# A change to a kernel

A Trainium2 kernel in raw Bass. Each change is traced through the code before it is run; then its result is given, and at the end why.

## The inputs

From the reference program:

~~~python
kernel_name = 'mk_metaformer_d1_conv_nchw256_r4_5e6be4'
~~~

The reference program's inputs, by name, type and shape:

~~~text
x: float32 [8, 64, 16, 16]
L0_conv_w_qkv: float32 [192, 64]
L0_conv_w_dw: float32 [192, 1, 5, 5]
L0_conv_w_pw: float32 [24, 8, 8]
L0_conv_w_proj: float32 [64, 128]
L0_conv_bn_gamma: float32 [64]
L0_conv_bn_beta: float32 [64]
L0_conv_bn_mean: float32 [64]
L0_conv_bn_var: float32 [64]
L0_ffn_Wg: float32 [64, 8]
L0_ffn_bg: float32 [8]
L0_ffn_W1: float32 [8, 64, 256]
L0_ffn_b1: float32 [8, 256]
L0_ffn_W2: float32 [8, 256, 64]
L0_ffn_b2: float32 [8, 64]
~~~

## The kernel

This version passes the check below. Parts that the changes do not touch are left out, as marked.

~~~python
from contextlib import ExitStack
import concourse.bass as bass
from concourse import mybir
import numpy as np
F32 = mybir.dt.float32
F32R = mybir.dt.float32r
ALU = mybir.AluOpType
ACT = mybir.ActivationFunctionType
AX = mybir.AxisListType
B, C, H, W = 8, 64, 16, 16
N = H * W
G, I = 24, 8
QKV = G * I
DY = DX = 5
PAD = DY // 2
HEADS = 16
HD = HEADS * I
HH = HD // 2
KW = HH + 1
NW = HD + HEADS
E, HID, KC = 8, 256, 2
PAIRS = B // 2
PARTS = 2
OF_PART = PAIRS // PARTS
TILES = 4
PT = TILES * 128
LN_C_EPS, LN_T_EPS, BN_EPS, ATT_EPS = 1e-6, 1e-5, 1e-5, 1e-15
C_HEAD = 0
# ... lines 29 to 49 stand in the diff
        def sb(name, shape, dt=F32):
            return ctx.enter_context(nc.sbuf_tensor(name, shape, dt))
        def sem(name):
            return ctx.enter_context(nc.semaphore(name))
        X = sb("X", [128, 4 * N])
# ... lines 55 to 62 stand in the diff
        WARM = sb("WARM", [128, 128])
        WP = sb("WP", [128, C])
        VEC = sb("VEC", [128, 4 * C + E])
# ... lines 66 to 70 left out
        INV = sb("INV", [128, 2, C])
        BIAS = sb("BIAS", [128, C])
        HALF = sb("HALF", [128, C])
        EULER = sb("EULER", [128, 16])
# ... lines 75 to 87 stand in the diff
        VAR1 = sb("VAR1", [128, 4, 16])
        DEV1 = sb("DEV1", [128, 16])
# ... lines 90 to 96 stand in the diff
        KR = sb("KR", [128, PAIRS, 4, HD])
        VM = sb("VM", [128, PAIRS, 2, 4, 2, KW])
        KV = sb("KV", [128, 2, 2, NW])
        DEN = sb("DEN", [128, 2, TILES, HEADS])
        SM = sb("SM", [128, PAIRS, 2, TILES])
        XS = sb("XS", [128, PAIRS, PT], F32R)
# ... lines 103 to 118 stand in the diff
        X2 = late(8, 2, C)
        XC2 = late(2, TILES, C)
        XHL = late(2, TILES, 2, C)
# ... lines 122 to 128 stand in the diff
                else hidden_more[:, slot - IN_MS, :]
        WH = W1[:, 0:2 * PT].rearrange("p (k t) -> p k t", k=2)
        outs = XP[:, :].rearrange("p (s n) -> p s n", s=PAIRS)
        PAR = CST[:, C_PAR:C_PAR + 2]
        PS = ctx.enter_context(nc.psum_tensor("PS", [128, 8, 512], F32))
# ... lines 134 to 146 stand in the diff
        TOKEN_BANK = 5
        GATE_BANKS = 1, 4
        QUAD = 4
        WEIGHTED, ADDED_BY_POOL = 6, 4
        x_in, dw_in = [sem("x_in_0"), sem("x_in_1")], sem("dw_in")
        cst_in, sel_in, pw_in, wq_in = sem("cst_in"), sem("sel_in"), sem("pw_in"), sem("wq_in")
        ones_made, ident_made, centre_made = sem("ones_made"), sem("ident_made"), sem("centre_made")
        vec_in, w1_in, w2_in = sem("vec_in"), sem("w1_in"), sem("w2_in")
# ... lines 155 to 174 stand in the diff
        a_filled, a_read = ([sem(f"a_{k}{s}") for s in range(PAIRS)] for k in ("filled", "read"))
        b_filled, b_read = ([sem(f"b_{k}{s}") for s in range(PAIRS)] for k in ("filled", "read"))
        A_KV, A_NUM, A_ATTT, A_XT = 1, 2, 3, 4
        B_QT, B_NUM, B_PROJ = 1, 2, 3
        gate_ready, gate_read = sem("gate_ready"), sem("gate_read")
        gap_ready, exp_ready, wdn_ready = sem("gap_ready"), sem("exp_ready"), sem("wdn_ready")
        turned, wt_read, tokens_read, wt_out = sem("turned"), sem("wt_read"), sem("tokens_read"), sem("wt_out")
        wb_in = [[sem(f"wb_in_{slot}{ep}") for ep in range(E // 2)] for slot in range(2)]
        h_ready, gelu_done, w2_done, y_read = sem("h_ready"), sem("gelu_done"), sem("w2_done"), sem("y_read")
        out_ready, stored, added = sem("out_ready"), sem("stored"), sem("added")
        wh_in, weighted, biased = sem("wh_in"), sem("weighted"), sem("biased")
        v_chain = sem("v_chain")
        def in_token_order(k, first, last):
            pixels = slice(first, last)
            return (XP[:, 512 * k:512 * k + 512].rearrange("p (r q t) -> p r q t", q=4, r=4)[:, pixels],
                    X[:, 512 * k:512 * k + 512].rearrange("p (t q r) -> p r q t", q=4, r=4)[:, pixels])
        def pixel(j, rows):
# ... lines 192 to 219 stand in the diff
        def _(sp):
            sp.dma_start(X[:, 0:2 * N], x[:, 0:2 * N]).then_inc(x_in[0], 16)
            sp.dma_start(X[:, 2 * N:4 * N], x[:, 2 * N:4 * N]).then_inc(x_in[1], 16)
            for h in range(2):
                sp.dma_start(WQ[C * h:C * h + C, :], w_qkv).then_inc(wq_in, 16)
            sp.dma_start(PW[:, :, :].rearrange("p g o -> p (g o)"),
                         w_pw.unsqueeze(0).broadcast_to([W, I, QKV])).then_inc(pw_in, 16)
            sp.dma_start(CST[:, :], consts).then_inc(cst_in, 16)
            sp.dma_start(VEC[:, :], vectors.unsqueeze(0).broadcast_to([128, 4 * C + E])).then_inc(vec_in, 16)
            sp.dma_start(WP[:, :], w_proj).then_inc(wp_in, 16)
# ... lines 230 to 242 left out
            def spread_weights(s):
# ... lines 244 to 246 left out
                for first, last in parts:
                    for b in range(2):
# ... lines 249 to 251 left out
                        i.then_inc(wb_in[s % 2][first], 16)
            def spread_over_hidden():
                sp.wait_ge(w_low, 3)
                for k in range(2):
                    sp.dma_start(WH[:, k, :].rearrange("p (b n) -> p b n", b=2),
                                 spread[PAIRS - 1].rearrange("(b e) n -> e b n", b=2)[WEIGHTED + k].unsqueeze(0)
                                 .broadcast_to([128, 2, N])).then_inc(wh_in, 16)
# ... lines 259 to 272 left out
            sp.wait_ge(stored, 16 * PAIRS)
        @block.gpsimd
        def _(pool):
            pool.memset(WARM[:, :], 0.0).then_inc(warm_set, 1)
            pool.memset(IDT[:, :], 1.0).then_inc(ones_made, 1)
# ... lines 278 to 287 left out
                               fill=1.0 - 1.0 / C, base=0, channel_multiplier=-1).then_inc(centre_made, 1)
            pool.memset(EPS1[:, :], LN_C_EPS).then_inc(pads_set, 1)
            pool.memset(HALF[:, :], -0.5).then_inc(pads_set, 1)
# ... lines 291 to 296 stand in the diff
                pool.tensor_copy(*in_token_order(k, 2 - k, 3 - k)).then_inc(xp_p, 1)
# ... lines 298 to 312 stand in the diff
            def exponential(part):
                tiles = SOFTMAX_PARTS[part]
# ... lines 315 to 324 left out
            for e in range(ADDED_BY_POOL):
                pool.wait_ge(y_read, E * s + e + 1)
                if e >= 1:
                    pool.wait_ge(added, e)
# ... lines 329 to 399 stand in the diff
                    act.wait_ge(b_filled[s - 2], B_NUM)
                for b in range(2):
                    i = act.activation(
                        QT[:, s % 2, b, :].rearrange("p (y q r) -> p r q y", q=4, r=4),
                        PS[:, CHAIN_BANK[s] + 1, :].rearrange("p (r q b y) -> p b r q y", r=4, q=4, b=2)[:, b],
                        ACT.Relu)
                i.then_inc(b_read[s], 1)
            def copy_attt(s):
# ... lines 408 to 410 left out
                act.activation(ATTT[:, s % 2, :], PS[:, CHAIN_BANK[s], :], ACT.Copy).then_inc(a_read[s], 1)
            def square_xc(s):
# ... lines 413 to 415 left out
                act.activation(SQ2[:, s % 2, :, 0:C], XC2[:, s % 2], ACT.Square, scale=C ** -0.5).then_inc(sq2_ready, 1)
            def copy_xs(s):
                act.wait_ge(a_filled[s], A_XT)
                act.activation(XS[:, s, :], PS[:, CHAIN_BANK[s], :], ACT.Copy).then_inc(a_read[s], 1)
            def read_tokens(s):
# ... lines 421 to 424 left out
                act.activation(outs[:, s, :], PS[:, TOKEN_BANK, 0:N], ACT.Copy).then_inc(tokens_read, 1)
            def gelu(s, e):
                for k in range(KC * e, KC * e + KC):
                    n = KC * E * s + k
                    act.wait_ge(h_ready, n + 1)
                    if n >= HRING:
# ... lines 431 to 448 stand in the diff
            square_xc(0)
            copy_attt(1)
# ... lines 451 to 478 left out
        def _(dve):
            chain = [0]
            def link(i):
# ... lines 482 to 489 stand in the diff
            def statistics(k):
                for jp in (2 * k, 2 * k + 1):
                    dve.wait_ge(tokens_up, jp + 1)
                    for n in range(4):
# ... lines 494 to 503 stand in the diff
            dve.wait_ge(stats_done, 2)
            dve.tensor_tensor(VAR1[:, 0, :], STATS[:, :, 1], STATS[:, :, 4], ALU.subtract)
            link(dve.tensor_tensor(VAR1[:, 1, :], STATS[:, :, 2], STATS[:, :, 5], ALU.add))
            link(dve.scalar_tensor_tensor(out=VAR1[:, 2, :], in0=VAR1[:, 0, :], scalar=0.25, in1=VAR1[:, 0, :],
                                          op0=ALU.mult, op1=ALU.mult))
            dve.scalar_tensor_tensor(out=VAR1[:, 3, :], in0=VAR1[:, 1, :], scalar=1.0 / C, in1=VAR1[:, 2, :],
                                     op0=ALU.mult, op1=ALU.add).then_inc(var_ready, 1)
# ... lines 511 to 515 left out
            link(dve.scalar_tensor_tensor(out=NWT[:, 2, :], in0=NWT[:, 1, :], scalar=-0.5, in1=NWT[:, 0, :],
                                          op0=ALU.mult, op1=ALU.mult))
            dve.scalar_tensor_tensor(out=R1[:, :, :].rearrange("p j h -> p (j h)"), in0=NWT[:, 2, :], scalar=1.5,
                                     in1=NWT[:, 0, :], op0=ALU.add, op1=ALU.mult).then_inc(r1_ready, 1)
            dve.wait_ge(r1_ready, 1)
            def scale_qkv(j):
# ... lines 522 to 583 stand in the diff
                    dve.wait_ge(b_filled[s - 2], B_NUM)
                kv = PS[:, CHAIN_BANK[s], 0:2 * KW].rearrange("p (b v) -> p b v", b=2)
                own = CST[:, C_HEAD:C_HEAD + HEADS].unsqueeze(1)
                for half in range(2):
                    rows, heads = slice(HH * half, HH * half + HH), slice(8 * half, 8 * half + 8)
# ... lines 589 to 591 left out
                dve.tensor_tensor(KV[:, s % 2, :, HD:NW], kv[:, :, HH:KW].broadcast_to([128, 2, HEADS]),
                                  own.broadcast_to([128, 2, HEADS]), ALU.mult).then_inc(a_read[s], 1)
# ... lines 594 to 617 left out
            def whole(s):
                dve.tensor_tensor(X2[:, 2 * s:2 * s + 2].rearrange("p h b c -> p b h c"),
                                  projected(s)[:, 0].rearrange("p (b h) c -> p b h c", b=2),
                                  XB[:, 0, TILES * s:TILES * s + TILES, :].rearrange("p (b h) c -> p b h c", b=2),
                                  ALU.add).then_inc(b_read[s], 1)
            def variance(s):
                dve.wait_ge(sq2_ready, s + 1)
                dve.tensor_reduce(SM[:, s, 0, :], SQ2[:, s % 2], AX.X, ALU.add).then_inc(v2_ready, 1)
            def scale(s):
# ... lines 627 to 630 left out
                dve.tensor_tensor(XHL[:, s % 2, :, 0, :].bitcast(F32R), XC2[:, s % 2],
                                  SM[:, s, 1, :].unsqueeze(2).broadcast_to([128, TILES, C]), ALU.mult).then_inc(hi_ready, 1)
# ... lines 633 to 639 left out
            def read_gates(part):
# ... lines 641 to 644 left out
                of = PS[:, GATE_BANKS[part], 0:2 * E * count].rearrange("p (t k e) -> p k t e", k=2, e=E)
                link(dve.tensor_tensor(logits, of[:, 0], VEC[:, 4 * C:4 * C + E].unsqueeze(1)
                                       .broadcast_to([128, count, E]), ALU.add))
                dve.tensor_tensor(logits, of[:, 1], logits, ALU.add).then_inc(gate_read, 1)
                dve.wait_ge(gate_read, part + 1)
            def gaps(part):
# ... lines 651 to 654 left out
                dve.tensor_tensor(GAP[:, 0, tiles], LARGEST[:, tiles, 1], LARGEST[:, tiles, 0],
                                  ALU.subtract).then_inc(gap_ready, 1)
# ... lines 657 to 666 left out
            def softmax(part):
                tiles, pairs = SOFTMAX_PARTS[part], slice(OF_PART * part, OF_PART * (part + 1))
# ... lines 669 to 682 left out
            def combine(s, ep):
# ... lines 684 to 692 left out
                def weigh(e):
                    bank, at, end = y_part(s, e)
# ... lines 695 to 716 left out
            def add_biases():
                s = PAIRS - 1
                dve.wait_ge(tokens_read, PAIRS)
                for first in (0, 2):
                    dve.wait_ge(wb_in[s % 2][first], 32 * (s // 2 + 1))
# ... lines 722 to 728 left out
            def weigh_last(e):
# ... lines 730 to 735 left out
                bank, at, end = y_part(s, e)
# ... lines 737 to 739 left out
            def finish():
                s = PAIRS - 1
                dve.wait_ge(added, ADDED_BY_POOL)
                for e in range(ADDED_BY_POOL, WEIGHTED):
                    dve.wait_ge(y_read, E * s + e + 1)
                    link(dve.tensor_tensor(outs[:, s, :], outs[:, s, :], WY[:, e % 4, :], ALU.add))
                dve.wait_ge(w2_done, E * PAIRS)
                bank, at, end = y_part(s, WEIGHTED)
                dve.tensor_tensor(outs[:, s, :], PS[:, bank, at:end], outs[:, s, :], ALU.add).then_inc(out_ready, 1)
# ... lines 749 to 761 stand in the diff
            attend(0)
            read_kv(2)
# ... lines 764 to 808 left out
        def _(pe):
            def mm(bank, cols, lhsT, rhs, start, stop, parts=128):
                return pe.matmul(PS[0:parts, bank, cols[0]:cols[1]], lhsT, rhs, start=start, stop=stop)
# ... lines 812 to 825 left out
            def turn_tokens(k):
                pe.wait_ge(xp_v, k + 1)
                for j in range(4 * k, 4 * k + 4):
# ... lines 829 to 832 left out
                    i = pe.transpose(PS[:, STATS_BANKS[j // 2], 128 * (j % 2):128 * (j % 2) + 128],
                                     pixel(j, slice(0, 128)), IDT[:, :])
                    if j % 2 == 1:
                        i.then_inc(tokens_up, 1)
            def centre_weights():
# ... lines 838 to 850 stand in the diff
                    for h in (0, 1) if j % 2 == 0 else (1, 0):
                        rows = slice(C * h, C * h + C)
                        i = mm(QKV_BANKS[jp][h], (QKV * (j % 2), QKV * (j % 2) + QKV),
                               pixel(j, rows), WQC[rows, :], True, True)
                i.then_inc(qkv_ready, 1)
            pe.wait_ge(ident_made, 1)
            turn_tokens(0)
# ... lines 858 to 912 stand in the diff
                        i = pe.matmul(PS[rows, CHAIN_BANK[s], 0:2 * KW], KR[:, s, r, rows],
# ... lines 914 to 919 stand in the diff
            def num(s):
                pe.wait_ge(a_read[s], A_KV)
                pe.wait_ge(b_read[s], B_QT)
                for t in range(TILES):
                    i = mm(CHAIN_BANK[s] + t // 2, (NW * (t % 2), NW * (t % 2) + NW),
# ... lines 925 to 934 left out
            def proj(s):
                pe.wait_ge(a_read[s], A_ATTT)
                pe.wait_ge(wps_ready, 1)
# ... lines 938 to 947 left out
            def gate(part):
                pairs = range(OF_PART * part, OF_PART * (part + 1))
# ... lines 950 to 954 left out
                for s in pairs:
                    for t in range(TILES):
                        at = 2 * E * (TILES * (s - pairs[0]) + t)
# ... lines 958 to 960 left out
            def tokens(s):
                if s == 0:
                    pe.wait_ge(b_read[PAIRS - 1], B_PROJ)
# ... lines 964 to 990 left out
            def second_layer(s, e):
                pe.wait_ge(gelu_done, KC * (E * s + e) + KC)
                bank, at, end = y_part(s, e)
                if s == PAIRS - 1:
                    if bank in Y_BANKS:
                        pe.wait_ge(y_read, E * s - 4 + 2 * Y_BANKS.index(bank))
                    elif bank == TOKEN_BANK:
                        pe.wait_ge(tokens_read, PAIRS)
                    else:
                        pe.wait_ge(gelu_done, KC * E * PAIRS - 4 + LAST_Y_BANKS.index(bank) - 4 + 1)
# ... lines 1001 to 1013 left out
                for k, b in ((0, 0), (0, 1), (1, 1), (1, 0)):
                    i = pe.matmul(PS[C * b:C * b + C, bank, at:end],
# ... lines 1016 to 1028 stand in the diff
            attt(0)
            qt(2)
            qt(3)
# ... lines 1032 to 1081 left out
def kernel(x, L0_conv_w_qkv, L0_conv_w_dw, L0_conv_w_pw, L0_conv_w_proj, L0_conv_bn_gamma, L0_conv_bn_beta,
# ... lines 1083 to 1087 left out
    consts, select = constants()
    w_dw = a(L0_conv_w_dw).reshape(G, I, DY, DX).transpose(3, 1, 0, 2).reshape(DX * I, G * DY)
# ... lines 1090 to 1112 left out
~~~

## The check

Each version is built for the chip and then run in the instruction-level simulator with its race detector on. The run must end, and the outputs must be finite and agree with the reference within bounds. A version can fail by a data race, a semaphore race, a deadlock, NaN or inf, wrong values, a read of memory that it has not written, or a refusal by the build. The simulator fills memory that was never written with NaN and refuses most reads of bytes that still belong to an earlier tile. The race detector takes semaphore waits and drains, with what follows from them, as order. Queue order serves between TensorE's matmuls and transposes, except in the row-tile case below; on another engine it does not order a compute instruction's write after an earlier compute instruction's read, whatever the distance. It also counts as data races, when nothing orders them, two engines on one PSUM bank and 32-partition quadrant, reads included; two matmuls from different row tiles of one tiling mode into one bank and quadrant; and two Pool instructions in which different Q7 cores both read or both write the same 16 partitions, the cores being counted from each operand's start partition. A wait on an engine's compute instruction covers its earlier compute instructions. Most reads of SBUF or PSUM bytes last written under another tensor's name are refused, padding included.

## Change 1, to the kernel above

~~~diff
--- before.py
+++ after.py
@@ -29,21 +29,22 @@
 C_PAR = C_HEAD + HEADS
 C_IOTA = C_PAR + 2
 C_END = C_IOTA + E
-SELW = (2 * W - 1) * I
 LOW = 64
+SPAN = 11
+BLOCK = 4
+SHIFTS, FIRST_SHIFT, PADDED = 8, -2, 12
+LATE_SIZE = 6400
 def constants():
     c = np.zeros((128, C_END), np.float32)
     p = np.arange(128)
     c[:, C_HEAD:C_HEAD + HEADS] = (p // I)[:, None] == np.arange(HEADS)
     c[:, C_PAR:C_PAR + 2] = ((p // H) % 2)[:, None] == np.arange(2)
     c[:, C_IOTA:C_IOTA + E] = np.arange(E)
-    s = np.zeros((DX, I, 2 * W - 1, I), np.float32)
+    s = np.zeros((DX, I, SPAN, I), np.float32)
     for dx in range(DX):
         for i in range(I):
-            s[dx, i, dx - PAD + W - 1, i] = 1
-    both = np.zeros((LOW + DX * I, SELW), np.float32)
-    both[0:DX * I] = both[LOW:] = s.reshape(DX * I, SELW)
-    return c, both
+            s[dx, i, dx + 3, i] = 1
+    return c, s.reshape(DX * I, SPAN * I)
 def build(nc, x, w_qkv, w_dw, w_pw, w_proj, vectors, wg, w1, b1, w2, b2, consts, select, out):
     ctx = ExitStack()
     with ctx:
@@ -55,8 +56,8 @@
         CEN = sb("CEN", [128, 128])
         IDT = sb("IDT", [128, 128])
         CST = sb("CST", [128, C_END])
-        SELF = sb("SELF", [LOW + DX * I, SELW])
-        WDF = sb("WDF", [LOW + DX * I, G * DY])
+        SEL = sb("SEL", [DX * I, SPAN * I])
+        WD = sb("WD", [DX * I, G * DY])
         PW = sb("PW", [128, G, I])
         WQ = sb("WQ", [128, QKV])
         WQC = sb("WQC", [128, QKV])
@@ -75,13 +76,13 @@
         EPS1 = sb("EPS1", [128, 1])
         WPS = sb("WPS", [128, 2, C])
         WPM = sb("WPM", [128, 1])
-        SEL = sb("SEL", [LOW + DX * I, SELW], F32R)
-        WD = sb("WD", [LOW + DX * I, G * DY], F32R)
         WGS = sb("WGS", [128, 2, E], F32R)
         WT = sb("WT", [2 * OF_PART * E, PARTS, N])
         W1H, W1L = sb("W1H", [128, E * HID], F32R), sb("W1L", [128, E * HID], F32R)
-        RS = sb("RS", [128, G, DY, W])
-        BAND = sb("BAND", [128, G * DY * 128])
+        PWQ = sb("PWQ", [128, 3, 2, I])
+        RS = sb("RS", [128, SHIFTS, 2 * 3 * DY])
+        BANDS = sb("BANDS", [128, 3 * 2 * DY, PADDED * I])
+        LATE = sb("LATE", [128, LATE_SIZE])
         XP = sb("XP", [128, 4 * N])
         WY = sb("WY", [128, 4, N])
         STATS = sb("STATS", [128, 16, 6])
@@ -90,7 +91,10 @@
         NWT = sb("NWT", [128, 3, 16])
         R1 = sb("R1", [128, 8, 2])
         MS = sb("MS", [128, 16, 3 * HD])
-        QP = sb("QP", [128, G, H * B])
+        MSQ = sb("MSQ", [128, PAIRS, 3, 8, BLOCK, I])
+        HEADWISE = sb("HEADWISE", [128, 2, 3 * 8 * 128])
+        QP = HEADWISE[:, 0, :].rearrange("p (q g t) -> p q g t", q=3, g=2)
+        CV = HEADWISE[:, 1, :].rearrange("p (n r t) -> p n r t", n=3, r=4)
         XB = sb("XB", [128, 2, 16, C])
         XBM = sb("XBM", [128, 16])
         SQ2 = sb("SQ2", [128, 2, TILES, C + 1])
@@ -103,16 +107,17 @@
         PLACE = sb("PLACE", [128, 16, E], mybir.dt.uint32)
         GAP = sb("GAP", [128, 5, 16])
         WDN = sb("WDN", [128, 2, PAIRS, 2, E])
-        band = BAND[:, :].rearrange("p (g d m) -> p g d m", g=G, d=DY)
         taken = [0]
         def late(*dims):
             first = taken[0]
             taken[0] += int(np.prod(dims))
-            assert taken[0] <= G * DY * 128
+            assert taken[0] <= LATE_SIZE
             names = " ".join("abcde"[:len(dims)])
-            return BAND[:, first:taken[0]].rearrange(f"p ({names}) -> p {names}", **dict(zip("abcde", dims)))
+            return LATE[:, first:taken[0]].rearrange(f"p ({names}) -> p {names}", **dict(zip("abcde", dims)))
         HRING, IN_MS = 16, 12
-        hidden_more = late(HRING - IN_MS, PT)
+        over = HEADWISE[:, :, :].rearrange("p k t -> p (k t)")
+        hidden_more = over[:, 0:(HRING - IN_MS) * PT].rearrange("p (a b) -> p a b", b=PT)
+        WB = over[:, (HRING - IN_MS) * PT:(HRING - IN_MS) * PT + 2 * E * N].rearrange("p (a b c) -> p a b c", a=2, b=E)
         QT = late(2, 2, N)
         ATT = late(2, TILES, HD)
         ATTT = late(2, PT)
@@ -122,7 +127,6 @@
         LOGITS = late(16, E)
         LARGEST = late(16, E)
         ONEHOT = late(2, 16, E)
-        WB = late(2, E, N)
         def hidden(n):
             slot = n % HRING
             return MS[:, :, :].rearrange("p j c -> p (j c)")[:, PT * slot:PT * slot + PT] if slot < IN_MS \
@@ -134,13 +138,12 @@
         SOFTMAX_PARTS = slice(0, OF_PART * TILES), slice(OF_PART * TILES, PAIRS * TILES)
         STATS_BANKS, WQC_BANK, WARM_BANK = (0, 1, 6, 2), 7, 7
         WARM_UPS, TILE_BANKS = 3, (7, 5)
-        RS_BANKS = (3, 4, 5, 7)
+        RS_BANK = 3
         XT_BANKS = (3, 4)
         QKV_BANKS = (0, 1), (2, 6), (3, 4), (5, 7)
-        SCALED_V, SCALED_S = 8, 8
-        ON_POOL = 2
-        CONV_RING = (5, 6, 7, 0)
-        LAST_BANKS = (1, 0, 2)
+        TURNED_BANKS = (0, 1), (2, 6), (3, 4)
+        CONV_BANKS = (5, 7, 0, 1), (2, 6, 3, 4), (5, 7, 0, 1)
+        BACK_BANKS = (5, 7), (2, 6), (3, 4)
         CHAIN_BANK = (6, 0, 2, 4)
         H_FEW, H_MANY, FEW = (6, 7), (0, 1, 6, 7), 6
         Y_BANKS, LAST_Y_BANKS = (2, 3, 4), (2, 3, 4, 5, 6, 7, 0, 1)
@@ -155,20 +158,20 @@
         b1_in, b2_in, wp_in = sem("b1_in"), sem("b2_in"), sem("wp_in")
         warm_set = sem("warm_set")
         pads_set = sem("pads_set")
-        sel_high, wd_split = sem("sel_high"), sem("wd_split")
+        pwq_made, zeros_set = sem("pwq_made"), sem("zeros_set")
         rs_ready, rs_copied = sem("rs_ready"), sem("rs_copied")
         tokens_up, stats_done = sem("tokens_up"), sem("stats_done")
         wqc_ready, wqc_copied = sem("wqc_ready"), sem("wqc_copied")
         xp_v, xp_s, xp_p = sem("xp_v"), sem("xp_s"), sem("xp_p")
         var_ready, dev1_ready, r1_ready = sem("var_ready"), sem("dev1_ready"), sem("r1_ready")
         qkv_ready, scaled_v, scaled_s = sem("qkv_ready"), sem("scaled_v"), sem("scaled_s")
-        qp_first, qp_ready = sem("qp_first"), sem("qp_ready")
-        band_v, band_s, band_p = sem("band_v"), sem("band_s"), sem("band_p")
-        conv_ready, conv_moved = sem("conv_ready"), sem("conv_moved")
+        heads_turned, qp_v, qp_s = sem("heads_turned"), sem("qp_v"), sem("qp_s")
+        band_p, conv_ready, cv_v, cv_s = sem("band_p"), sem("conv_ready"), sem("cv_v"), sem("cv_s")
+        back_turned, q_first, q_v, q_s = sem("back_turned"), sem("q_first"), sem("q_v"), sem("q_s")
         xt_ready, xb_ready = sem("xt_ready"), sem("xb_ready")
         bn_guarded, inv_ready, wps_ready = sem("bn_guarded"), sem("inv_ready"), sem("wps_ready")
         w_high, w_low = sem("w_high"), sem("w_low")
-        ones_set, k_ready, v_ready, v_more = sem("ones_set"), sem("k_ready"), sem("v_ready"), sem("v_more")
+        ones_set, k_ready, v_more = sem("ones_set"), sem("k_ready"), sem("v_more")
         sq2_wanted, sq2_ready = sem("sq2_wanted"), sem("sq2_ready")
         v2_ready, r2_ready = sem("v2_ready"), sem("r2_ready")
         xh_ready, hi_ready = sem("xh_ready"), sem("hi_ready")
@@ -192,28 +195,31 @@
             return XP[rows, 128 * j:128 * j + 128]
         def qkv_heads(j, h):
             pair, xr = divmod(j, 4)
-            return (MS[:, 4 * (2 * h + pair) + xr, 0:3 * HD].rearrange("p (q h i) -> p h q i", q=3, i=I)[:, 0:8],
+            return (MSQ[:, 2 * h + pair, :, :, xr, :].rearrange("p q h i -> p h q i"),
                     PS[:, QKV_BANKS[j // 2][h], QKV * (j % 2):QKV * (j % 2) + QKV]
                     .rearrange("p (h q i) -> p h q i", q=3, i=I))
-        def head(h):
-            return MS[:, :, :].rearrange("p j (q h i) -> p h q j i", q=3, i=I)[:, h]
+        def first_half(s, q):
+            return MSQ[:, s, q].rearrange("p h x i -> p x h i")
         def h_bank(n):
             return H_FEW[n % 2] if n < FEW else H_MANY[(n - FEW) % 4]
         def h_before(n):
             return max((m for m in range(n) if h_bank(m) == h_bank(n)), default=None)
-        def quarter_rs(k):
-            return (RS[:, :, :, 4 * k:4 * k + 4].rearrange("p g d x -> p (g d) x"),
-                    PS[:, RS_BANKS[k], 0:480].rearrange("p (x m) -> p m x", x=4))
-        def masked_v(s, half, b):
-            return (VM[:, s, half, :, b, 0:HH], MS[:, 4 * s:4 * s + 4, 2 * HD + HH * half:2 * HD + HH * half + HH],
-                    PAR[:, b:b + 1])
+        def both_halves(n, k):
+            return PS[:, BACK_BANKS[n][k], :].rearrange("p (f x c) -> p f x c", f=2, x=4)
+        def second_half(n, s):
+            half, k = divmod(s, 2)
+            return both_halves(n, k)[:, half]
+        def masked_v(s, b):
+            return (VM[:, s, 0, :, b, 0:HH].rearrange("p x (h i) -> p x h i", h=8), first_half(s, 2), PAR[:, b:b + 1])
         def y_part(s, e):
             bank, at = (LAST_Y_BANKS[min(e, WEIGHTED)], 0) if s == PAIRS - 1 else (Y_BANKS[(E * s + e) // 2 % 3], N * (e % 2))
             return bank, at, at + N
-        def band_factors(g):
-            return (band[:, g].rearrange("p d (x o) -> p (d x) o", o=I),
-                    RS[:, g].rearrange("p d x -> p (d x)").unsqueeze(2).broadcast_to([128, DY * W, I]),
-                    PW[:, g, :].unsqueeze(1).broadcast_to([128, DY * W, I]))
+        def band_factors(q, g):
+            return (BANDS[:, DY * (2 * q + g):DY * (2 * q + g) + DY, 2 * I:2 * I + SHIFTS * I]
+                    .rearrange("p d (x o) -> p d x o", o=I),
+                    RS[:, :, 3 * DY * g + DY * q:3 * DY * g + DY * q + DY].rearrange("p x d -> p d x").unsqueeze(3)
+                    .broadcast_to([128, DY, SHIFTS, I]),
+                    PWQ[:, q, g, :].unsqueeze(1).unsqueeze(1).broadcast_to([128, DY, SHIFTS, I]))
         spread = nc.dram_tensor("spread_dram", (PAIRS, 2 * E, N), F32, kind="Internal").ap()
         block = ctx.enter_context(nc.Block())
         @block.sync
@@ -291,6 +297,8 @@
             pool.memset(EULER[:, :], float(np.e)).then_inc(pads_set, 1)
             pool.memset(SQ2[:, :, :, C:C + 1], LN_T_EPS).then_inc(pads_set, 1)
             pool.memset(KV[:, :, :, :], 0.0).then_inc(pads_set, 1)
+            pool.memset(BANDS[:, :, 0:2 * I], 0.0).then_inc(zeros_set, 1)
+            pool.memset(BANDS[:, :, (PADDED - 2) * I:PADDED * I], 0.0).then_inc(zeros_set, 1)
             pool.wait_ge(pads_set, 5)
             for k in range(2):
                 pool.wait_ge(x_in[k], 16)
@@ -298,15 +306,27 @@
             pool.wait_ge(cst_in, 16)
             pool.tensor_copy(VM[:, :, :, :, :, HH].rearrange("p s h r b -> p (s h r) b"),
                              PAR.unsqueeze(1).broadcast_to([128, 8 * PAIRS, 2])).then_inc(ones_set, 1)
-            pool.wait_ge(rs_copied, 4)
             pool.wait_ge(pw_in, 16)
-            for g in range(ON_POOL):
-                pool.tensor_tensor(*band_factors(g), ALU.mult).then_inc(band_p, 1)
+            pool.wait_ge(ones_set, 1)
+            for r in range(4):
+                rows = slice(32 * r, 32 * r + 32)
+                pool.tensor_copy(PWQ[rows, :, :, :], PW[rows].rearrange("p (g r q) o -> p r q g o", g=2, r=4)[:, r])\
+                    .then_inc(pwq_made, 1)
+            pool.wait_ge(pwq_made, 4)
+            pool.wait_ge(rs_copied, 1)
+            for n in range(3):
+                for g in range(2):
+                    pool.tensor_tensor(*band_factors(2 - n, g), ALU.mult).then_inc(band_p, 1)
             pool.wait_ge(vec_in, 16)
             pool.tensor_scalar(INV[:, 0, :], VEC[:, 3 * C:4 * C], BN_EPS, None, ALU.add).then_inc(bn_guarded, 1)
             pool.wait_ge(bn_guarded, 1)
             pool.tensor_tensor(INV[:, 1, 0:C // 2], INV[:, 0, 0:C // 2], HALF[:, 0:C // 2], ALU.pow).then_inc(inv_ready, 1)
             pool.tensor_tensor(INV[:, 1, C // 2:C], INV[:, 0, C // 2:C], HALF[:, C // 2:C], ALU.pow).then_inc(inv_ready, 1)
+            pool.wait_ge(scaled_v, 8)
+            pool.wait_ge(scaled_s, 8)
+            for s in range(PAIRS):
+                pool.tensor_copy(MS[:, 4 * s:4 * s + 4, 0:HH].rearrange("p x (h i) -> p x h i", h=8), first_half(s, 0))\
+                    .then_inc(q_first, 1)
             def deviation(s):
                 pool.wait_ge(v2_ready, s + 1)
                 pool.tensor_tensor(SM[:, s, 1, :], SM[:, s, 0, :], HALF[:, 0:TILES], ALU.pow).then_inc(r2_ready, 1)
@@ -329,71 +349,67 @@
                 pool.tensor_tensor(outs[:, s, :], outs[:, s, :], WY[:, e % 4, :], ALU.add).then_inc(added, 1)
         @block.scalar
         def _(act):
-            act.dma_start(WDF[:, :], w_dw).then_inc(dw_in, 16)
-            act.dma_start(SELF[:, :], select).then_inc(sel_in, 16)
+            act.dma_start(WD[:, :], w_dw[0:DX * I, :]).then_inc(dw_in, 16)
+            act.dma_start(SEL[:, :], select).then_inc(sel_in, 16)
             act.preload_act_table(ACT.Sqrt)
             act.wait_ge(x_in[0], 16)
             act.activation(*in_token_order(0, 3, 4), ACT.Copy).then_inc(xp_s, 1)
             act.wait_ge(x_in[1], 16)
             act.activation(*in_token_order(1, 2, 4), ACT.Copy).then_inc(xp_s, 1)
-            act.wait_ge(sel_in, 16)
-            act.activation(SEL[:, :], SELF[:, :], ACT.Copy).then_inc(sel_high, 1)
             def scale_qkv(j, h):
                 act.wait_ge(qkv_ready, j // 2 + 1)
                 to, of = qkv_heads(j, h)
                 act.activation(to, of, ACT.Copy, scale=R1[:, j, h:h + 1]).then_inc(scaled_s, 1)
-            def copy_rs(k):
-                act.wait_ge(rs_ready, k + 1)
-                act.activation(*quarter_rs(k), ACT.Copy).then_inc(rs_copied, 1)
+            def copy_rs():
+                act.wait_ge(rs_ready, 1)
+                act.activation(RS[:, :, :].rearrange("p x d -> p (x d)"), PS[:, RS_BANK, 0:SHIFTS * 2 * 3 * DY], ACT.Copy)\
+                    .then_inc(rs_copied, 1)
             act.wait_ge(wqc_ready, 1)
             act.activation(WQC[:, :], PS[:, WQC_BANK, 0:QKV], ACT.Copy).then_inc(wqc_copied, 1)
-            copy_rs(0)
-            copy_rs(1)
+            copy_rs()
             act.wait_ge(var_ready, 1)
             act.wait_ge(pads_set, 5)
             act.activation(DEV1[:, :], VAR1[:, 3, :], ACT.Sqrt, bias=EPS1[:, :]).then_inc(dev1_ready, 1)
-            copy_rs(2)
-            copy_rs(3)
             act.wait_ge(r1_ready, 1)
-            for j in range(SCALED_S):
+            for j in range(8):
                 scale_qkv(j, 1)
-            def bands(g):
-                for o in range(I):
-                    i = act.activation(band[:, g].rearrange("p d (x o) -> p o (d x)", o=I)[:, o],
-                                       RS[:, g].rearrange("p d x -> p (d x)"), ACT.Copy, scale=PW[:, g, o:o + 1])
-                i.then_inc(band_s, 1)
+            def fill_qp(n):
+                act.wait_ge(heads_turned, 2 * n + 2)
+                act.activation(QP[:, 2 - n, 1, :], PS[:, TURNED_BANKS[n][1], :], ACT.Copy).then_inc(qp_s, 1)
+            def take_conv(n):
+                for r in (2, 3):
+                    act.wait_ge(conv_ready, 4 * n + r + 1)
+                    act.activation(CV[:, n, r, :], PS[:, CONV_BANKS[n][r], 0:256], ACT.Copy).then_inc(cv_s, 1)
             def split_high():
                 act.preload_act_table(ACT.Gelu)
                 act.wait_ge(w1_in, 64)
                 act.activation(W1H[:, :], W1[:, :], ACT.Copy).then_inc(w_high, 1)
                 act.activation(WGS[:, 0, :], WG[:, :], ACT.Copy).then_inc(w_high, 1)
-            def relu_k(s, half):
-                act.activation(KR[:, s, :, HH * half:HH * half + HH],
-                               MS[:, 4 * s:4 * s + 4, HD + HH * half:HD + HH * half + HH], ACT.Relu).then_inc(k_ready, 1)
             def first_heads(s):
-                relu_k(s, 0)
+                act.activation(KR[:, s, :, 0:HH].rearrange("p x (h i) -> p x h i", h=8), first_half(s, 1), ACT.Relu)\
+                    .then_inc(k_ready, 1)
                 for b in range(2):
-                    to, of, one = masked_v(s, 0, b)
+                    to, of, one = masked_v(s, b)
                     act.activation(to, of, ACT.Copy, scale=one)
-            act.wait_ge(rs_copied, 4)
-            act.wait_ge(pw_in, 16)
-            bands(2)
-            bands(5)
-            bands(8)
-            act.wait_ge(scaled_v, SCALED_V)
-            act.wait_ge(scaled_s, SCALED_S)
+            def second_k(k):
+                act.wait_ge(back_turned, 2 + k + 1)
+                act.activation(KR[:, :, :, HH:HD].rearrange("p (f k) x c -> p k f x c", k=2)[:, k], both_halves(1, k),
+                               ACT.Relu).then_inc(k_ready, 1)
+            fill_qp(0)
+            fill_qp(1)
+            fill_qp(2)
+            act.wait_ge(scaled_v, 8)
+            act.wait_ge(scaled_s, 8)
             act.wait_ge(cst_in, 16)
-            first_heads(0)
-            bands(11)
+            for s in range(3):
+                first_heads(s)
+            take_conv(0)
+            first_heads(3)
             split_high()
-            bands(14)
-            first_heads(1)
-            bands(17)
-            first_heads(2)
-            bands(20)
-            first_heads(3)
-            bands(23)
-            act.wait_ge(conv_moved, 9)
+            take_conv(1)
+            for k in range(2):
+                second_k(k)
+            take_conv(2)
             def relu_qt(s):
                 act.wait_ge(b_filled[s], B_QT)
                 if s >= 2:
@@ -431,18 +447,13 @@
                         act.wait_ge(w2_done, (n - HRING) // KC + 1)
                     act.activation(hidden(n), PS[:, h_bank(n), :], ACT.Gelu, bias=B1[:, k:k + 1]).then_inc(gelu_done, 1)
             act.wait_ge(b1_in, 16)
-            def second_heads(s):
-                relu_k(s, 1)
-                if s >= 1:
-                    for b in range(2):
-                        to, of, one = masked_v(s, 1, b)
-                        act.activation(to, of, ACT.Copy, scale=one).then_inc(v_more, 1)
-            second_heads(0)
-            second_heads(1)
-            second_heads(2)
+            def second_q(s):
+                act.wait_ge(back_turned, 4 + s % 2 + 1)
+                act.activation(MS[:, 4 * s:4 * s + 4, HH:HD], second_half(2, s), ACT.Copy).then_inc(q_s, 1)
+            second_q(0)
+            second_q(2)
             relu_qt(0)
             relu_qt(1)
-            second_heads(3)
             copy_attt(0)
             relu_qt(2)
             relu_qt(3)
@@ -482,8 +493,6 @@
                 chain[0] += 1
                 i.then_inc(v_chain, 1)
                 dve.wait_ge(v_chain, chain[0])
-            def bands(g):
-                dve.tensor_tensor(*band_factors(g), ALU.mult).then_inc(band_v, 1)
             def order_tokens(k):
                 dve.wait_ge(x_in[k], 16)
                 dve.tensor_copy(*in_token_order(k, 0, 2 - k)).then_inc(xp_v, 1)
@@ -494,10 +503,6 @@
                         i = dve.bn_stats(STATS[:, 4 * jp + n, :], PS[:, STATS_BANKS[jp], C * n:C * n + C])
                 i.then_inc(stats_done, 1)
             order_tokens(0)
-            dve.wait_ge(dw_in, 16)
-            link(dve.tensor_copy(WD[:, :], WDF[:, :]))
-            dve.tensor_tensor(WD[LOW:LOW + DX * I, :], WDF[LOW:LOW + DX * I, :], WD[LOW:LOW + DX * I, :].bitcast(F32),
-                              ALU.subtract).then_inc(wd_split, 1)
             order_tokens(1)
             statistics(0)
             statistics(1)
@@ -522,62 +527,58 @@
                 dve.wait_ge(qkv_ready, j // 2 + 1)
                 to, of = qkv_heads(j, 0)
                 dve.tensor_scalar(to, of, R1[:, j, 0:1], None, ALU.mult).then_inc(scaled_v, 1)
-            for j in range(SCALED_V):
+            for j in range(8):
                 scale_qkv(j)
-            dve.wait_ge(scaled_v, SCALED_V)
-            dve.wait_ge(scaled_s, SCALED_S)
-            dve.wait_ge(pads_set, 5)
-            qp = QP[:, :, :].rearrange("p g (y b) -> p g b y", b=B)
-            def move_head(h):
-                dve.wait_ge(conv_ready, h + 1)
-                of = PS[:, CONV_RING[h % 4], 0:3 * 128].rearrange("p (q y b) -> p q b y", q=3, b=B)
-                dve.transpose(head(8 + h), of).then_inc(conv_moved, 1)
-            def move_last(q):
-                dve.wait_ge(conv_ready, 10 - q)
-                dve.transpose(head(15)[:, q], PS[:, LAST_BANKS[q], 0:128].rearrange("p (y b) -> p b y", b=B))\
-                    .then_inc(conv_moved, 1)
-            for h in range(8):
-                if h == 0:
-                    dve.transpose(qp[:, 0], head(0)[:, 0]).then_inc(qp_first, 1)
-                    dve.transpose(qp[:, 1:3], head(0)[:, 1:3]).then_inc(qp_ready, 1)
-                else:
-                    dve.transpose(qp[:, 3 * h:3 * h + 3], head(h)).then_inc(qp_ready, 1)
-                if h == 1:
-                    dve.wait_ge(rs_copied, 4)
-                    dve.wait_ge(pw_in, 16)
-                if h > 0:
-                    bands(3 * h)
-                    bands(3 * h + 1)
-                if h >= 3:
-                    move_head(h - 3)
-                if h == 5:
-                    dve.wait_ge(inv_ready, 2)
-                    dve.wait_ge(vec_in, 16)
-                    dve.wait_ge(wp_in, 16)
-                    link(dve.tensor_tensor(INV[:, 0, :], INV[:, 1, :], VEC[:, 0:C], ALU.mult))
-                    link(dve.tensor_tensor(BIAS[:, :], VEC[:, 2 * C:3 * C], INV[:, 0, :], ALU.mult))
-                    link(dve.tensor_tensor(BIAS[:, :], VEC[:, C:2 * C], BIAS[:, :], ALU.subtract))
-                    link(dve.tensor_tensor(WPS[:, 0, :], WP[:, :], INV[:, 0, :], ALU.mult))
-                    link(dve.tensor_reduce(WPM[:, :], WPS[:, 0, :], AX.X, ALU.add))
-                    dve.scalar_tensor_tensor(out=WPS[:, 1, :], in0=WPM[:, :].broadcast_to([128, C]), scalar=-1.0 / C,
-                                             in1=WPS[:, 0, :], op0=ALU.mult, op1=ALU.add).then_inc(wps_ready, 1)
-                if h == 6:
-                    for k in range(2):
-                        dve.wait_ge(xt_ready, k + 1)
-                        i = dve.tensor_tensor(
-                            XB[:, 0, :, :].rearrange("p (h t) c -> p t h c", h=2)[:, 4 * k:4 * k + 4],
-                            PS[:, XT_BANKS[k], :].rearrange("p (t h c) -> p t h c", t=4, h=2),
-                            BIAS[:, :].unsqueeze(1).unsqueeze(1).broadcast_to([128, 4, 2, C]), ALU.add)
-                        i.then_inc(xb_ready, 1)
-                if h == 7:
-                    dve.wait_ge(xb_ready, 2)
-                    link(dve.tensor_reduce(XBM[:, :], XB[:, 0, :, :], AX.X, ALU.add))
-                    link(dve.scalar_tensor_tensor(out=XB[:, 1, :, :], in0=XBM[:, :].unsqueeze(2).broadcast_to([128, 16, C]),
-                                                  scalar=-1.0 / C, in1=XB[:, 0, :, :], op0=ALU.mult, op1=ALU.add))
-            move_head(5)
-            move_head(6)
-            move_last(2)
-            dve.wait_ge(conv_moved, 8)
+            def fill_qp(n):
+                dve.wait_ge(heads_turned, 2 * n + 1)
+                dve.tensor_copy(QP[:, 2 - n, 0, :], PS[:, TURNED_BANKS[n][0], :]).then_inc(qp_v, 1)
+            def take_conv(n):
+                for r in (0, 1):
+                    dve.wait_ge(conv_ready, 4 * n + r + 1)
+                    dve.tensor_copy(CV[:, n, r, :], PS[:, CONV_BANKS[n][r], 0:256]).then_inc(cv_v, 1)
+            def second_v(k):
+                dve.wait_ge(back_turned, k + 1)
+                for b in range(2):
+                    dve.tensor_scalar(VM[:, :, 1, :, b, 0:HH].rearrange("p (f k) x c -> p k f x c", k=2)[:, k],
+                                      both_halves(0, k), PAR[:, b:b + 1], None, ALU.mult).then_inc(v_more, 1)
+            def second_q(s):
+                dve.wait_ge(back_turned, 4 + s % 2 + 1)
+                dve.tensor_copy(MS[:, 4 * s:4 * s + 4, HH:HD], second_half(2, s)).then_inc(q_v, 1)
+            def normalisation():
+                dve.wait_ge(inv_ready, 2)
+                dve.wait_ge(vec_in, 16)
+                dve.wait_ge(wp_in, 16)
+                link(dve.tensor_tensor(INV[:, 0, :], INV[:, 1, :], VEC[:, 0:C], ALU.mult))
+                link(dve.tensor_tensor(BIAS[:, :], VEC[:, 2 * C:3 * C], INV[:, 0, :], ALU.mult))
+                link(dve.tensor_tensor(BIAS[:, :], VEC[:, C:2 * C], BIAS[:, :], ALU.subtract))
+                link(dve.tensor_tensor(WPS[:, 0, :], WP[:, :], INV[:, 0, :], ALU.mult))
+                link(dve.tensor_reduce(WPM[:, :], WPS[:, 0, :], AX.X, ALU.add))
+                dve.scalar_tensor_tensor(out=WPS[:, 1, :], in0=WPM[:, :].broadcast_to([128, C]), scalar=-1.0 / C,
+                                         in1=WPS[:, 0, :], op0=ALU.mult, op1=ALU.add).then_inc(wps_ready, 1)
+            def residual():
+                for k in range(2):
+                    dve.wait_ge(xt_ready, k + 1)
+                    i = dve.tensor_tensor(
+                        XB[:, 0, :, :].rearrange("p (h t) c -> p t h c", h=2)[:, 4 * k:4 * k + 4],
+                        PS[:, XT_BANKS[k], :].rearrange("p (t h c) -> p t h c", t=4, h=2),
+                        BIAS[:, :].unsqueeze(1).unsqueeze(1).broadcast_to([128, 4, 2, C]), ALU.add)
+                    i.then_inc(xb_ready, 1)
+            def centred_residual():
+                dve.wait_ge(xb_ready, 2)
+                link(dve.tensor_reduce(XBM[:, :], XB[:, 0, :, :], AX.X, ALU.add))
+                link(dve.scalar_tensor_tensor(out=XB[:, 1, :, :], in0=XBM[:, :].unsqueeze(2).broadcast_to([128, 16, C]),
+                                              scalar=-1.0 / C, in1=XB[:, 0, :, :], op0=ALU.mult, op1=ALU.add))
+            fill_qp(0)
+            fill_qp(1)
+            fill_qp(2)
+            dve.wait_ge(cst_in, 16)
+            take_conv(0)
+            for k in range(2):
+                second_v(k)
+            normalisation()
+            take_conv(1)
+            residual()
+            take_conv(2)
             def read_kv(s):
                 dve.wait_ge(a_filled[s], A_KV)
                 if s >= 2:
@@ -749,13 +750,12 @@
             def split_low(part):
                 cols = slice(E * HID // 2 * part, E * HID // 2 * (part + 1))
                 dve.tensor_tensor(W1L[:, cols], W1[:, cols], W1H[:, cols].bitcast(F32), ALU.subtract).then_inc(w_low, 1)
-            for b in range(2):
-                dve.tensor_scalar(*masked_v(0, 1, b), None, ALU.mult).then_inc(v_ready, 1)
-            move_last(1)
+            second_q(1)
+            second_q(3)
             dve.wait_ge(w_high, 2)
             split_low(0)
-            move_last(0)
             read_kv(0)
+            centred_residual()
             split_low(1)
             dve.tensor_tensor(WGS[:, 1, :], WG[:, :], WGS[:, 0, :].bitcast(F32), ALU.subtract).then_inc(w_low, 1)
             read_kv(1)
@@ -838,13 +838,15 @@
                 pe.wait_ge(centre_made, 1)
                 pe.wait_ge(wq_in, 32)
                 mm(WQC_BANK, (0, QKV), CEN[:, :], WQ[:, :], True, True).then_inc(wqc_ready, 1)
-            def rs(k):
-                pe.wait_ge(sel_high, 1)
-                pe.wait_ge(wd_split, 1)
-                for j in range(4):
-                    xo = 4 * k + j
-                    i = mm(RS_BANKS[k], (120 * j, 120 * j + 120), SEL[:, (W - 1 - xo) * I:(W - 1 - xo) * I + 128],
-                           WD[:, :], True, True)
+            def rs():
+                pe.wait_ge(sel_in, 16)
+                pe.wait_ge(dw_in, 16)
+                for n in range(SHIFTS):
+                    for r in range(4):
+                        at = 2 * 3 * DY * n
+                        i = pe.matmul(PS[32 * r:32 * r + 32, RS_BANK, at:at + 2 * 3 * DY].rearrange("p (g d) -> p g d", g=2),
+                                      SEL[:, I * (SHIFTS - 1 - n):I * (SHIFTS - 1 - n) + BLOCK * I],
+                                      WD[:, :].rearrange("k (g r d) -> k r g d", g=2, r=4)[:, r], start=True, stop=True)
                 i.then_inc(rs_ready, 1)
             def qkv(jp):
                 for j in (2 * jp, 2 * jp + 1):
@@ -858,55 +860,84 @@
             warm_up(1)
             turn_tokens(1)
             centre_weights()
-            rs(0)
-            rs(1)
-            rs(2)
+            rs()
             pe.wait_ge(wqc_copied, 1)
-            rs(3)
             pe.wait_ge(stats_done, 2)
             qkv(0)
             qkv(1)
-            pe.wait_ge(rs_copied, 3)
+            pe.wait_ge(rs_copied, 1)
             qkv(2)
-            pe.wait_ge(rs_copied, 4)
             qkv(3)
-            pe.wait_ge(scaled_v, 6)
-            pe.wait_ge(scaled_s, 6)
-            for t in range(8):
-                i = pe.transpose(PS[:, XT_BANKS[t // 4], 128 * (t % 4):128 * (t % 4) + 128],
-                                 X[:, 128 * t:128 * t + 128], IDT[:, :])
-                if t % 4 == 3:
-                    i.then_inc(xt_ready, 1)
-            pe.wait_ge(scaled_v, SCALED_V)
-            pe.wait_ge(scaled_s, SCALED_S)
-            for h in range(8):
-                if h >= 4:
-                    pe.wait_ge(conv_moved, h - 3)
-                for q in (2, 1, 0) if h == 7 else (0, 1, 2):
-                    bank, at = (LAST_BANKS[q], 0) if h == 7 else (CONV_RING[h % 4], 128 * q)
-                    if h == q == 0:
-                        pe.wait_ge(qp_first, 1)
-                    else:
-                        pe.wait_ge(qp_ready, h + 1)
-                    if 3 * h + q < ON_POOL:
-                        pe.wait_ge(band_p, 3 * h + q + 1)
-                    elif q < 2:
-                        pe.wait_ge(band_v, 2 * h + q + 1 - ON_POOL)
-                    else:
-                        pe.wait_ge(band_s, h + 1)
-                    for dy in (PAD, 0, 1, 3, 4):
-                        first, last = max(0, PAD - dy), min(H, H + PAD - dy)
-                        i = mm(bank, (at + B * first, at + B * last), band[:, 3 * h + q, dy, :],
-                               QP[:, 3 * h + q, B * (first + dy - PAD):B * (last + dy - PAD)], dy == PAD, dy == DY - 1)
-                    if q == 2 or h == 7:
-                        i.then_inc(conv_ready, 1)
+            def turn_heads(n, pairs, last):
+                for g in range(2):
+                    for s in pairs:
+                        i = pe.transpose(PS[:, TURNED_BANKS[n][g], 128 * s:128 * s + 128],
+                                         MSQ[:, s, 2 - n, 4 * g:4 * g + 4].rearrange("p h x i -> p (h x i)"), IDT[:, :])
+                    if last:
+                        i.then_inc(heads_turned, 1)
+            def turn_back(n):
+                pe.wait_ge(cv_v, 2 * n + 2)
+                pe.wait_ge(cv_s, 2 * n + 2)
+                for k in range(2):
+                    for r in range(4):
+                        i = pe.transpose(PS[:, BACK_BANKS[n][k], :]
+                                         .rearrange("p (x g r o) -> p r g x o", x=8, g=2, r=4)[:, r],
+                                         CV[:, n, r, 128 * k:128 * k + 128], IDT[:, :])
+                    i.then_inc(back_turned, 1)
+            def turn_input():
+                for t in range(8):
+                    i = pe.transpose(PS[:, XT_BANKS[t // 4], 128 * (t % 4):128 * (t % 4) + 128],
+                                     X[:, 128 * t:128 * t + 128], IDT[:, :])
+                    if t % 4 == 3:
+                        i.then_inc(xt_ready, 1)
+            TAPS = [(off, dy) for dy in (PAD, 0, 1, 3, 4) for off in (0, 1, -1)]
+            def conv(n, between):
+                q = 2 - n
+                pe.wait_ge(band_p, 2 * n + 2)
+                pe.wait_ge(zeros_set, 2)
+                for m, (off, dy) in enumerate(TAPS):
+                    if m in between:
+                        between[m]()
+                    y0, y1 = max(0, PAD - dy), min(H, H + PAD - dy)
+                    t0, t1 = max(0, -off), min(BLOCK, BLOCK - off)
+                    for r in range(4):
+                        rows = slice(32 * r, 32 * r + 32)
+                        for c in range(4):
+                            g, half = divmod(c, 2)
+                            at = BLOCK * I * (1 - off)
+                            i = pe.matmul(
+                                PS[32 * c:32 * c + 32, CONV_BANKS[n][r], 0:256]
+                                .rearrange("p (s t y) -> p s t y", s=2, t=8)[:, :, 2 * t0:2 * t1, y0:y1],
+                                BANDS[rows, DY * (2 * q + g) + dy, at:at + BLOCK * I],
+                                QP[rows, q, g, :].rearrange("p (s t y) -> p s t y", s=4, t=8)
+                                [:, 2 * half:2 * half + 2, 2 * (t0 + off):2 * (t1 + off), y0 + dy - PAD:y1 + dy - PAD],
+                                start=m == 0, stop=m == len(TAPS) - 1)
+                        if m == len(TAPS) - 1:
+                            i.then_inc(conv_ready, 1)
+            pe.wait_ge(scaled_v, 4)
+            pe.wait_ge(scaled_s, 4)
+            turn_heads(0, (0, 2), False)
+            turn_heads(1, (0, 2), False)
+            pe.wait_ge(scaled_v, 8)
+            pe.wait_ge(scaled_s, 8)
+            turn_heads(0, (1, 3), True)
+            turn_heads(1, (1, 3), True)
+            turn_heads(2, range(PAIRS), True)
+            pe.wait_ge(qp_v, 1)
+            pe.wait_ge(qp_s, 1)
+            conv(0, {})
+            pe.wait_ge(qp_v, 3)
+            pe.wait_ge(qp_s, 3)
+            conv(1, {6: lambda: turn_back(0)})
+            def turn_k_and_input():
+                turn_back(1)
+                turn_input()
+            pe.wait_ge(v_more, 4)
+            conv(2, {6: turn_k_and_input})
             def kv(s):
-                pe.wait_ge(k_ready, PAIRS + s + 1)
-                if s == 0:
-                    pe.wait_ge(v_ready, 2)
-                    pe.wait_ge(ones_set, 1)
-                else:
-                    pe.wait_ge(v_more, 2 * s)
+                pe.wait_ge(k_ready, PAIRS + 2)
+                pe.wait_ge(v_more, 4)
+                pe.wait_ge(ones_set, 1)
                 for r in range(4):
                     for half in (0, 1) if r % 2 == 0 else (1, 0):
                         rows = slice(HH * half, HH * half + HH)
@@ -914,6 +945,8 @@
                                       VM[:, s, half, r].rearrange("p b v -> p (b v)"), start=r == 0, stop=r == 3)
                 i.then_inc(a_filled[s], 1)
             def qt(s):
+                pe.wait_ge(q_first, PAIRS)
+                pe.wait_ge(q_v if s % 2 else q_s, s // 2 + 1)
                 for r in range(4):
                     i = pe.transpose(PS[:, CHAIN_BANK[s] + 1, 128 * r:128 * r + 128], MS[:, 4 * s + r, 0:HD], IDT[:, :])
                 i.then_inc(b_filled[s], 1)
@@ -1016,13 +1049,14 @@
                                   W2[:, KC * e + k, :], hidden(KC * (E * s + e) + k)[:, N * b:N * b + N],
                                   start=begins and k == 0, stop=ends and k == KC - 1)
                 i.then_inc(w2_done, 1)
-            pe.wait_ge(conv_moved, 9)
+            kv(0)
             pe.wait_ge(xb_ready, 2)
-            kv(0)
-            pe.wait_ge(conv_moved, 10)
+            turn_back(2)
+            pe.wait_ge(cv_v, 6)
+            pe.wait_ge(cv_s, 6)
+            kv(1)
             qt(0)
             qt(1)
-            kv(1)
             num(0)
             kv(2)
             num(1)
~~~

### Trace

1. Hunks in order.
- Constants: `select` becomes (40, 88); SPAN, BLOCK, SHIFTS, PADDED and LATE_SIZE appear.
- SBUF: SELF/WDF become SEL/WD (40 rows, fp32). RS shrinks. BAND becomes BANDS plus LATE. PWQ, MSQ and HEADWISE (holding QP and CV) are new. hidden_more and WB move onto HEADWISE.
- PSUM names: RS_BANK 3, TURNED_BANKS, CONV_BANKS, BACK_BANKS.
- Semaphores: sel_high, wd_split, qp_first, qp_ready, conv_moved, band_v/s, v_ready go; heads_turned, qp_v/s, cv_v/s, back_turned, q_first, q_v/s, pwq_made, zeros_set come.
- Helpers qkv_heads, first_half, both_halves, masked_v, band_factors.
- Pool: zero pads, PWQ, six bands, q_first copies. ACT and DVE: fills, conv copies, second halves. PE: rs, turn_heads, conv, turn_back, new kv/qt waits and tail order.

2. Space. `late` totals X2 1024 + XC2 512 + XHL 1024 + QT 1024 + ATT 1024 + ATTT 1024 + LOGITS 128 + LARGEST 128 + ONEHOT 256 = 6144, within 6400. `over` has 6144 columns: hidden_more 2048 and WB 4096 fill it exactly. Removed SBUF is 84352 bytes per partition, added 75968, so the total shrinks.

3. rs. `SEL[:, I*(7-n) : +32]` ends at 56+32 = 88 for n=0, the tensor's end. Row (xi,i) picks dx+3 = 7-n+xi, so dx = xi-(n-2)+2, the tap for output x n-2 relative to the block. WD's `(g r d)` is 2·4·15 = 120, with d=(q,dy). The output is 32 partitions at 32r, columns 30n..30n+30, up to 240, all in bank 3. Each has start=True with no accumulation, so clearing bits loses no data. All 32 matmuls start at row 0, so no two row tiles meet. K=40 by M=32 at quadrant starts fits the strip addressing. qkv(2) rewrites bank 3 after `rs_copied` 1; qkv(3)'s bank 7 follows `wqc_copied`.

4. Bands. Data occupy columns 16..80, zeros 0..16 and 80..96, so all 96 are written; PE waits `zeros_set` 2 and `band_p` 2n+2. Pool fills q=2,1,0, as conv consumes. off=0 reads 32..64 (n=2..5), off=1 reads 0..32, off=-1 reads 64..96; for off=1, output x 0 and 1 fall on zeros, which is right for a five-wide tap. Do the PWQ copies clash among Q7 cores? Copy r touches only partitions 32r..32r+32, disjoint in both PW and PWQ. The full-width band reads come after `pool.wait_ge(pwq_made, 4)`, which the Trainium skill's GPSIMD engine page requires when another core wrote the bytes. Ahead of the copies, `pool.wait_ge(ones_set, 1)` orders them after the full-width VM copy; closed.

5. Turning heads. j=0..3 give MSQ pairs 0 (h=0) and 2 (h=1), matching `turn_heads(0, (0, 2), False)` after scaled 4 on both engines. Those waits also free QKV banks 0,1,2,6, which are the targets. Pairs 1,3 and banks 3,4 wait for 8. heads_turned goes 1,2 (n=0), 3,4, 5,6; DVE waits 2n+1, ACT 2n+2. Partition = (r, xr, i) for head 4g+r, which matches the WD and PW orders.

6. conv. QP per q,g is 512 = s 4 × t 8 × y 16. Token order from in_token_order is (x block, image, y), so t = 2·block+image and slicing by 2·t0 is right. Output per row tile r goes to bank CONV_BANKS[n][r], per c to quadrant c. Could two row tiles meet in one bank? Four r have four distinct banks in every n. m=0 is off 0, dy 2 with y 0..16 and all t: it covers all 256 columns with start=True once per bank and quadrant. m=1 (off 1) writes t 0..6, m=14 (off -1, dy 4) writes t 2..8, y 0..14; both accumulate onto written elements. conv_ready rises by 1 per r at m=14, so thresholds 4n+r+1 fit; matmuls complete in program order by the skill's TensorE page.

7. Bank reuse.
- conv(0) 5,7,0,1: 5,7 released by scaled 8; 0,1 by qp_v 1, qp_s 1.
- conv(1) 2,6,3,4: released by qp 3 and 3. turn_back(0) inside writes 5,7 after cv 2/2.
- conv(2) 5,7,0,1: second_v's reads of 5,7 end by `v_more` 4; 0,1 were read by cv_s 2.
- Inside, turn_back(1) writes 2,6 and turn_input 3,4 after cv 4/4.
- turn_back(2) writes 3,4 after `xb_ready` 2 and cv 6/6.
- kv(0) bank 6 after k_ready 6 (four first_heads plus two second_k). kv(1) bank 0, qt(0) 7, qt(1) 1 after cv 6/6. kv(2) bank 2 by k_ready 6. qt(2) bank 3 needs q_s 2, the last ACT read of it; qt(3) bank 5 by cv_v 6, and its q_v 2 ends DVE reads of bank 4.
The printed order puts qt(2) and qt(3) after num(1); kv(3)'s call is left out. ACT and DVE read different banks in every paired copy.

8. turn_back layout. CV partitions are (g, half, xo, o); the output view `p r g x o` has x = 4·half+xo and channels (g r o), so both_halves gives f, x, c. s = 2·half+k agrees with second_half's divmod and `(f k)`. The output view is [128,2,8,8] against a 128-column input: 128 elements in the same order, three free dims. fp32 transposes do not have the skill's narrow-element pairing, and nothing accumulates. Whether the builder wants equal ranks is not shown.

9. Missing waits on removed blocks? First-half VM writes by ACT carry no increment; kv waits on k_ready 6, whose last two increments (second_k) follow them. VM's ones column: `ones_set` 1. MS is written by pool (0:64) and ACT/DVE (64:128); qt waits q_first 4 and q_s or q_v. gelu's later writes into MS follow relu_qt(3), which follows those PE reads; hidden_more over QP follows the same chain. WB's DMA waits are in left-out lines; the tensor is reached only after gating, later than turn_back(2) on PE. The views all belong to HEADWISE, so no foreign name arises.

10. Deadlock. DVE: take_conv(0), second_v (turn_back(0) in conv(1)), normalisation (inv_ready, Pool after bands), take_conv(1), residual (turn_input in conv(2)), take_conv(2), second_q. ACT: take_conv(0), split_high, take_conv(1), second_k (turn_back(1)), take_conv(2), second_q. PE: conv(1)'s turn_back(0) needs only cv 2/2; conv(2) needs v_more 4; turn_back(1) needs cv 4/4, which DVE signals before residual. kv(0) needs second_k, which ACT reaches without PE's later work. turn_back(2) needs residual. No cycle.

11. Moved centred_residual stays on DVE with links, after `xb_ready` 2 and read_kv(0), before attend(0) uses further data. BIAS is linked before residual. Every new semaphore has one incrementing engine, so no threshold can be met by another's increments.

12. Weighing. No fault was met. The riskiest new access is conv(2)'s reuse of banks 5 and 7 under second_v's reads, closed by `pe.wait_ge(v_more, 4)`. Residual risk is builder acceptance of the transpose's reshaped output and left-out uses of deleted names. A pass is the forecast.

Verdict before the run: it passes the check (chance of passing: 80 in 100).

### Result

The version passed the check.

## Why change 1 passed

A near version failed with a data race:

~~~text
PsumBankConflict: PSUM bank conflict (core 0): Activation READ(PS) and the earlier DVE READ(PS) both use PSUM bank 3, partitions 0-31, and nothing orders them: the earlier instruction is DVE instruction #60 and engine Activation is only synchronized with DVE instructions through #59.
Prior Instruction I-603 : DVE TensorCopy wait:S[back_turned]>=5 out=[dt.float32@MS_set+3136:[[6144, 128], [384, 4], [1, 64]]] in=[dt.float32@PS_set+1792:[[4096, 128], [1, 256]]]  update:S[q_moved]++1
[cut]
~~~

From that version to this one (the hunks that bear on the fault; 6 others are left out):

~~~diff
--- before.py
+++ after.py
@@ -201,15 +201,15 @@
         def first_half(s, q):
             return MSQ[:, s, q].rearrange("p h x i -> p x h i")
-        def second_half(n, s):
-            half, k = divmod(s, 2)
-            return PS[:, BACK_BANKS[n][k], :].rearrange("p (f x c) -> p f x c", f=2, x=4)[:, half]
         def h_bank(n):
             return H_FEW[n % 2] if n < FEW else H_MANY[(n - FEW) % 4]
         def h_before(n):
             return max((m for m in range(n) if h_bank(m) == h_bank(n)), default=None)
-        def masked_v(s, half, b):
-            of = first_half(s, 2) if half == 0 else second_half(0, s)
-            to = VM[:, s, half, :, b, 0:HH]
-            return (to.rearrange("p x (h i) -> p x h i", h=8) if half == 0 else to, of, PAR[:, b:b + 1])
+        def both_halves(n, k):
+            return PS[:, BACK_BANKS[n][k], :].rearrange("p (f x c) -> p f x c", f=2, x=4)
+        def second_half(n, s):
+            half, k = divmod(s, 2)
+            return both_halves(n, k)[:, half]
+        def masked_v(s, b):
+            return (VM[:, s, 0, :, b, 0:HH].rearrange("p x (h i) -> p x h i", h=8), first_half(s, 2), PAR[:, b:b + 1])
         def y_part(s, e):
             bank, at = (LAST_Y_BANKS[min(e, WEIGHTED)], 0) if s == PAIRS - 1 else (Y_BANKS[(E * s + e) // 2 % 3], N * (e % 2))
@@ -449,7 +450,7 @@
             def second_q(s):
                 act.wait_ge(back_turned, 4 + s % 2 + 1)
-                act.activation(MS[:, 4 * s:4 * s + 4, HH:HD], second_half(2, s), ACT.Copy).then_inc(q_moved, 1)
+                act.activation(MS[:, 4 * s:4 * s + 4, HH:HD], second_half(2, s), ACT.Copy).then_inc(q_s, 1)
             second_q(0)
-            second_q(1)
+            second_q(2)
             relu_qt(0)
             relu_qt(1)
@@ -536,11 +537,12 @@
                     dve.wait_ge(conv_ready, 4 * n + r + 1)
                     dve.tensor_copy(CV[:, n, r, :], PS[:, CONV_BANKS[n][r], 0:256]).then_inc(cv_v, 1)
-            def second_v(s):
-                dve.wait_ge(back_turned, s % 2 + 1)
+            def second_v(k):
+                dve.wait_ge(back_turned, k + 1)
                 for b in range(2):
-                    dve.tensor_scalar(*masked_v(s, 1, b), None, ALU.mult).then_inc(v_more, 1)
+                    dve.tensor_scalar(VM[:, :, 1, :, b, 0:HH].rearrange("p (f k) x c -> p k f x c", k=2)[:, k],
+                                      both_halves(0, k), PAR[:, b:b + 1], None, ALU.mult).then_inc(v_more, 1)
             def second_q(s):
                 dve.wait_ge(back_turned, 4 + s % 2 + 1)
-                dve.tensor_copy(MS[:, 4 * s:4 * s + 4, HH:HD], second_half(2, s)).then_inc(q_moved, 1)
+                dve.tensor_copy(MS[:, 4 * s:4 * s + 4, HH:HD], second_half(2, s)).then_inc(q_v, 1)
             def normalisation():
                 dve.wait_ge(inv_ready, 2)
@@ -749,5 +751,5 @@
                 cols = slice(E * HID // 2 * part, E * HID // 2 * (part + 1))
                 dve.tensor_tensor(W1L[:, cols], W1[:, cols], W1H[:, cols].bitcast(F32), ALU.subtract).then_inc(w_low, 1)
-            second_q(2)
+            second_q(1)
             second_q(3)
             dve.wait_ge(w_high, 2)
~~~

The easiest place to break was the last copy out of PSUM. `BACK_BANKS` gives `turn_back(2)` banks 3 and 4. `second_half` takes `half, k = divmod(s, 2)`, so s = 0 and 2 lie in bank 3 and s = 1 and 3 in bank 4. Each call waits only for a `back_turned` count that PE raises, and nothing orders the two engines' copies against each other. What keeps it right is the split by bank: ACT runs `second_q(0)` and `second_q(2)`, DVE `second_q(1)` and `second_q(3)`.

The near version had 0 and 1 on ACT, 2 and 3 on DVE. In its message, I-603 writes `MS_set+3136` = 8·384 + 64, so s = 2, and reads `PS_set+1792` = 3·512 + 256, the second half of bank 3, after `back_turned` 5. The Activation read is cut off; it is likely `second_q(0)`, the other half of that bank. Bank 4 had the same pairing for s = 1 and 3, which the printed message does not report.

The rule is in the message and in the check: two engines on one bank and quadrant, reads included. The Trainium skill's PSUM page measures the same collision on silicon. `q_v` and `q_s` then let `qt(s)` wait on the engine that copied its pair. A simulator pass settles nothing about the chip.

The trace in hindsight. The forecast was right. Step 7 decided it: it gives bank 3's last reads to ACT (`q_s`) and bank 4's to DVE (`q_v`), and says "ACT and DVE read different banks in every paired copy". It never ran `divmod(s, 2)` over the four `second_q` calls, the place where the near version failed. Step 12 named the `v_more` wait on banks 5 and 7 as riskiest instead. Step 9's account of WB rested on left-out lines. The result settles step 8's open doubt about the reshaped transpose output and step 12's about left-out uses of deleted names: the build accepted both.

To carry over. When PSUM copies are shared between ScalarE and VectorE, compute the bank of each call's index and check that concurrent reads of one bank and quadrant stay on one engine or are ordered by a wait; disjoint columns do not help.
